# A change to a kernel

A Trainium2 kernel in raw Bass. Each change is traced through the code before it is run; then its result is given, and at the end why.

## The inputs

From the reference program:

~~~python
kernel_name = 'mk_seq_postln_d1_jaxref_r4_83cfb6'
~~~

The reference program's inputs, by name, type and shape:

~~~text
L0_attn_x: float32 [2, 4096, 256]
L0_attn_WA: float32 [16, 256]
L0_attn_WB: float32 [16, 256]
L0_attn_WC: float32 [256, 16]
L0_attn_WD: float32 [256, 256]
L0_attn_bD: float32 [256]
L0_attn_Wg: float32 [256, 256]
L0_attn_bg: float32 [256]
L0_ffn_attention_mask: float32 [4, 1, 1024, 1024]
L0_ffn_position_ids: int32 [4, 1024]
L0_ffn_router_w: float32 [256, 1]
L0_ffn_router_b: float32 [1]
L0_ffn_wq: float32 [256, 256]
L0_ffn_wk: float32 [256, 256]
L0_ffn_wv: float32 [256, 256]
L0_ffn_wo: float32 [256, 256]
L0_ffn_w1: float32 [256, 1024]
L0_ffn_w2: float32 [1024, 256]
L0_ffn_ln1: float32 [256]
L0_ffn_ln2: float32 [256]
~~~

## The kernel

This version passes the check below. Parts that the changes do not touch are left out, as marked.

~~~python
from contextlib import ExitStack
import numpy as np
import concourse.bass as bass
from concourse import mybir
ALU = mybir.AluOpType
ACT = mybir.ActivationFunctionType
F32 = mybir.dt.float32
BF16 = mybir.dt.bfloat16
F32R = mybir.dt.float32r
I32 = mybir.dt.int32
X = mybir.AxisListType.X
P = 128
B, S, D = 2, 4096, 256
N = 16
F = 1024
H, HD = 16, 16
KD = D // P
T = 4
GT = T * P
NG = S // GT
NGB = B * NG
NT = NG * T
XBUF = 4
XS = 3
BROW = 64
HROWS = 3 * N
K = S // 8
MS = 1024
C = K // P
# ... lines 30 to 34 left out
DIGIT = 4
CAND = 2 ** DIGIT - 1
ROUNDS = 32 // DIGIT
BYTES = 4
# ... lines 39 to 59 left out
PI2_B = float(np.float32(2 * np.pi - PI2_A).view(np.uint32).__and__(np.uint32(0xFFFFF000)).view(np.float32))
PI2_C = float(2 * np.pi - PI2_A - PI2_B)
PI_MAX = float(np.nextafter(np.float32(np.pi), np.float32(0)))
INV_FREQ = [float(v) for v in np.float32(1.0) / np.power(np.float32(ROPE_BASE), np.arange(0, HD, 2, dtype=np.float32) / np.float32(HD))]
# ... lines 64 to 70 left out
    def link(self, ins):
        self.eng.wait_ge(self.sem, self.done(ins))
def build(nc, x_in, WA, WB, WC, WD, bD, Wg, bg, mask_in, pos_in, router_w, router_b,
          wq, wk, wv, wo, w1, w2, ln1, ln2, out):
    with ExitStack() as ctx:
# ... lines 76 to 84 left out
        mt_dram = [nc.dram_tensor(f"mt_scratch{b}", (MS, K), F32, kind="Internal").ap() for b in range(B)]
        ps = ctx.enter_context(nc.psum_tensor("ps", [P, 8, 512], F32))
        ident = sb("ident", [P, P])
        h_parts = under(*[(f"h_parts{j}", [P, GT], F32R) for j in range(2)])
        nmask = [sb("nmask0", [P, C, K])]
        wgd_lo, = under(("wgd_lo", [P, KD, 2 * D], F32R))
        nmask.append(sb("nmask1", [P, C, K]))
# ... lines 92 to 131 left out
        counts = sb("counts", [P, B, CAND])
        enough = sb("enough", [P, B, CAND])
        steps = sb("steps", [P, 2, CAND])
        digit = sb("digit", [P, B, 1])
# ... lines 136 to 145 left out
        geq = lo_vals.rearrange("p b c v n -> p b (c v) n")[:, :, 0:CAND, :]
# ... lines 147 to 170 left out
        m_rows = [m[:, 0:C * MS].rearrange("p (c s) -> p c s", c=C) for m in (big, arena)]
# ... lines 172 to 174 left out
        m_turned = [[early[n // 4][:, n % 4 * K:(n % 4 + 1) * K] for n in range(MS // P)],
                    [big[:, n * K:(n + 1) * K] for n in range(MS // P)]]
        ms = [sb(f"ms{b}", [P, 6, C]) for b in range(B)]
        hnT = sb("hnT", [P, KD, K])
# ... lines 179 to 183 left out
        grid = scratch(0, CAND * NT, BF16).rearrange("p (h c n) -> p h c n", h=2, c=CAND)
# ... lines 185 to 188 left out
        key = scratch(1376, B * BYTES * NT // 2, BF16).rearrange("p (b k n) -> p b k n", b=B, k=BYTES)
        left = scratch(1504, B * NT // 2, BF16).rearrange("p (b n) -> p b n", b=B)
        w_rest = scratch(1536, B * 3 * NT).rearrange("p (b k n) -> p b k n", b=B, k=3)
        pos_val = scratch(1728, B * NT).rearrange("p (b n) -> p b n", b=B)
        onT = sb("onT", [P, H // HG, K])
# ... lines 194 to 198 left out
        qkT = [arena[:, 4096 * m:4096 * (m + 1)].bitcast(BF16)[0:ER, 0:H * K].rearrange("r (h n) -> r h n", h=H)
# ... lines 200 to 202 left out
        sm = [arena2[:, n * K:(n + 1) * K] for n in range(4)]
        pr = [arena2[:, 2048 + n * K:2048 + (n + 1) * K] for n in range(4)]
# ... lines 205 to 219 left out
        pool_const = sem("pool_const")
        geq_ready = sems("geq_ready")
        cnt_sum = sems("cnt_sum")
# ... lines 223 to 238 left out
        mT_ready = sems("mT_ready")
# ... lines 240 to 247 left out
        hnT1_ready = sems("hnT1_ready")
# ... lines 249 to 254 left out
        angle_ready = sems("angle_ready")
# ... lines 256 to 301 left out
        t_ready = sem("t_ready")
        s_ready = sem("s_ready")
        var_ready = sem("var_ready")
        rq_ready = sem("rq_ready")
        nb_ready = sem("nb_ready")
        ob_ready = sem("ob_ready")
        r2_ready = sem("r2_ready")
        dve_step = sem("dve_step")
        out_stored = sems("out_stored")
# ... lines 311 to 317 stand in the diff
        units = [(c, h) for c in range(C) for h in range(HG)]
        def hg_is(hg, n):
            return isinstance(hg, int) and hg == n
        def first(b, hg):
            return b == 0 and hg_is(hg, 0)
        def unit_number(b, hg, u):
            return (hg + b * TURNS) * UNITS + u
        def second_out(b, c):
            return ps[:, O_BANKS[c], 0:D] if b == B - 1 else ps[:, 6 + c // 2, (c % 2) * D:(c % 2 + 1) * D]
# ... lines 327 to 340 left out
        def _(sp):
# ... lines 342 to 346 left out
            sp.dma_start(rw_row[:, :], router_w.rearrange("d a -> a d").broadcast_to((P, D))).then_inc(router_loaded, 16)
            sp.dma_start(rb_col[:, :], router_b.rearrange("(a d) -> a d", a=1).broadcast_to((P, 1))).then_inc(router_loaded, 16)
# ... lines 349 to 360 left out
            for G in range(NGB):
                if G + XBUF < NGB:
# ... lines 363 to 367 left out
            for b in range(B):
                for n in range(MS // P):
                    sp.wait_ge(mT_ready[b], n + 1)
                    sp.dma_start(mt_dram[b][n * P:(n + 1) * P, :], m_turned[b][n]).then_inc(mT_stored[b], 16)
            for j in range(2):
                sp.wait_ge(out_stored[j], 16 * NGB // 2)
            sp.wait_ge(scattered, 16 * B * C)
        @block.gpsimd
        def _(pool):
            pool.memset(bias_row[:, :], 0.0).then_inc(bias_zeroed, 1)
            pool.memset(ident[:, :], 0.0).then_inc(ident_ready, 1)
            pool.wait_ge(ident_ready, 1)
            pool.affine_select(out=ident[:, :], in_=ident[:, :], compare_op=ALU.not_equal, fill=1.0, base=0,
# ... lines 381 to 393 left out
            pool.memset(zeros[:, :], 0.0).then_inc(pool_const, 1)
            pool.memset(ones_b[:, :], 1.0).then_inc(pool_const, 1)
            pool.wait_ge(pool_const, 2)
            pool.affine_select(out=below_b[:, :], in_=ones_b[:, :], compare_op=ALU.is_gt, fill=0.0, base=0,
                               pattern=[[1, P]], channel_multiplier=-1).then_inc(pool_const, 1)
            for half, step in enumerate((2 ** DIGIT, 1)):
                pool.iota(grid[:, half], [[step, CAND], [0, NT]], base=step, channel_multiplier=0,
                          allow_small_or_imprecise_dtypes=True).then_inc(pool_const, 1)
                pool.memset(steps[:, half, :], float(step)).then_inc(pool_const, 1)
            pool.iota(hi_rep[:, :, :], [[1, P], [0, NT]], base=0, channel_multiplier=0,
                      allow_small_or_imprecise_dtypes=True).then_inc(pool_const, 1)
            pool.iota(lo_row[:, :], [[1, C]], base=0, channel_multiplier=0,
                      allow_small_or_imprecise_dtypes=True).then_inc(pool_const, 1)
            for b in range(B):
                pool.iota(vals[:, b, 0, :], [[0, NT]], base=0, channel_multiplier=1,
                          allow_small_or_imprecise_dtypes=True).then_inc(pool_const, 1)
                pool.iota(vals[:, b, 1, :], [[1, NT]], base=0, channel_multiplier=0,
                          allow_small_or_imprecise_dtypes=True).then_inc(pool_const, 1)
            for k in range(HD // 2):
                pool.memset(inv_f[:, k:k + 1], INV_FREQ[k]).then_inc(pool_const, 1)
            def total(G, q):
                pool.wait_ge(t_ready, 2 * G + q + 1)
                if q == 1 and G + 1 < NGB:
# ... lines 417 to 421 left out
                pool.tensor_tensor(s, s, u_sb[q][:, :, :], ALU.subtract).then_inc(s_ready, 1)
# ... lines 423 to 438 left out
            def positions():
                pool.wait_ge(pos_loaded, 16 * 2 * B)
                steps_p.done(pool.tensor_copy(pos_val[:, :, 0:MS // P], pos_tok[:, :, :]))
                steps_p.link(pool.tensor_copy(pos_val[:, :, MS // P:NT], pos_last[:, :, :].broadcast_to((P, B, NT - MS // P))))
                for k in range(3):
                    steps_p.link(pool.tensor_copy(vals[:, :, POS + k, :], pos_val[:, :, :]))
                    if k < 2:
                        steps_p.link(pool.tensor_tensor(pos_val[:, :, :], pos_val[:, :, :], vals[:, :, POS + k, :], ALU.subtract))
            def factors(b):
                pool.wait_ge(r2_ready, NG * (b + 1))
                pool.wait_ge(rq_ready, NG * (b + 1))
                steps_p.link(pool.tensor_tensor(vr[:, b, :], vq[:, b, :], rq[:, b, :], ALU.mult))
                pool.tensor_tensor(Wf[:, b, 1:3, :], r2[:, :, b, :], vr[:, b:b + 1, :].broadcast_to((P, 2, NT)),
                                   ALU.mult).then_inc(factors_ready[b], 1)
                pool.wait_ge(factors_ready[b], 1)
            def split_values(b):
# ... lines 455 to 457 left out
                for k in range(3):
                    v = vals[:, b, 2 + 3 * k:5 + 3 * k, :]
                    src = rest if k else Wf[:, b]
                    ins = pool.tensor_copy(v, src)
# ... lines 462 to 464 left out
                    else:
                        steps_p.link(ins)
                        steps_p.link(pool.tensor_tensor(rest, src, v, ALU.subtract))
            def rest_of_h(G):
# ... lines 469 to 472 left out
                pool.tensor_tensor(lo, h_sb[G % 2][2 * N:3 * N, :], lo.bitcast(F32), ALU.subtract).then_inc(h_lo_ready, 1)
            pool.wait_ge(pool_const, 9 + 2 * B + HD // 2)
            for G in range(-1, NGB + 1):
# ... lines 476 to 478 left out
                if 0 <= G < NGB:
# ... lines 480 to 482 left out
                if G == NG + 1:
                    factors(0)
                if G == NG + 2:
                    split_values(0)
                if G + 1 < NGB:
                    rest_of_h(G + 1)
            factors(1)
# ... lines 490 to 493 left out
            def rsqrt(dst, src, ready, n, signal):
                pool.wait_ge(ready, n)
                pool.tensor_tensor(dst, src, minus_half[:, 0:C], ALU.pow).then_inc(signal, 1)
            mask_rows = mask_in.rearrange("a o s t -> (a o s) t")
            pool.wait_ge(rows_ready[0], 3)
            for j in range(2):
                pool.wait_ge(out_stored[j], 16 * NGB // 2)
# ... lines 501 to 503 left out
            def gather_mask_rows(b):
                for c in range(C):
                    gather(m_rows[b][:, c, :], mask_rows, row_m[:, b, c:c + 1], m_rows_in[b])
# ... lines 507 to 522 left out
            for b in range(B):
                if b == 0:
                    pool.wait_ge(nm_done[0], C)
                    pool.memset(arena2[:, 2048:4096].rearrange("p (n k) -> p n k", n=4)[:, :, K - 1:K],
# ... lines 527 to 555 left out
        def _(pe):
            def transposes(G, c):
# ... lines 558 to 562 left out
                for t in range(T):
                    mm = pe.transpose(ps[:, 0, t * P:(t + 1) * P],
                                      x_sb[G % XBUF][:, t, c * P:(c + 1) * P], ident[:, :])
# ... lines 566 to 608 left out
            for c in range(KD):
                for m in range(2):
                    pe.transpose(ps[:, 2, (c * 2 + m) * N:(c * 2 + m + 1) * N],
                                 wab_raw[:, m, c * P:(c + 1) * P], ident[0:N, 0:N])
            for h in range(2):
                mm = pe.transpose(ps[0:HROWS, 5, h * P:(h + 1) * P], wc_raw[:, h, :], ident[:, :])
            mm.then_inc(wt_done, 1)
            transposes(0, 1)
            for c in range(KD):
                for m in range(2):
                    for h in range(2):
                        mm = pe.transpose(ps[:, 3 + c, m * D + h * P:m * D + (h + 1) * P],
                                          wraw[:, m, h, c * P:(c + 1) * P], ident[:, :])
# ... lines 622 to 627 left out
            for G in range(NGB):
                if G == 0:
                    gates(G, 0)
                if G + 2 < NGB:
# ... lines 632 to 634 left out
                if G + 2 < NGB:
                    transposes(G + 2, 1)
                if G + 1 < NGB:
                    recurrence_inputs(G + 1)
                gates(G, 1)
            def count(b, r):
                pe.wait_ge(geq_ready[b], r + 1)
                for n in range(NT // 4):
                    mm = pe.matmul(ps[:, R_BANK[b], CNT:CNT + 4 * CAND], ones_b[:, :], geq[:, b, :, 4 * n:4 * n + 4],
                                   start=(n == 0), stop=(n == NT // 4 - 1))
                mm.then_inc(cnt_sum[b], 1)
            def flag_sums(b):
                pe.wait_ge(flags_ready[b], 1)
                pe.matmul(ps[:, R_BANK[b], BEL:BEL + 2 * NT], below_b[:, :], flags[:, b, :, :], start=True, stop=True)
                pe.matmul(ps[:, R_BANK[b], TOT:TOT + 2 * NT], ones_b[:, :], flags[:, b, :, :], start=True,
                          stop=True).then_inc(flags_sum[b], 1)
            def pick(b, lo, hi, bank, at, signal):
                pe.wait_ge(lo_ready[b], 1)
                pe.wait_ge(at_ready[b], 1)
                for n in range(NT):
                    mm = pe.matmul(ps[:, bank, at:at + C * (hi - lo)], at_hi[:, b, :, n], lo_vals[:, b, :, lo:hi, n],
                                   start=(n == 0), stop=(n == NT - 1))
                mm.then_inc(signal[b], 1)
            def pick_rows(b):
# ... lines 659 to 682 stand in the diff
                for c in range(C):
                    pe.wait_ge(qk_ready[1], 3 + c // 2)
                    pe.wait_ge(v_ready[1], 3 + c // 2)
                    for k in range(C):
                        mm = pe.transpose(ps[:, M_BANKS[c], k * P:(k + 1) * P], m_k[0][:, k, c * P:(c + 1) * P], ident[:, :])
                    mm.then_inc(nm_done[0], 1)
            def turn_second_mask_columns():
                pe.wait_ge(m_k_in[1], 16 * C)
                for c in range(C):
                    for k in range(C):
                        mm = pe.transpose(ps[:, 2 + c, k * P:(k + 1) * P], m_k[1][:, k, c * P:(c + 1) * P], ident[:, :])
                    mm.then_inc(nm_done[1], 1)
            def turn_first_hn(b, c):
                pe.wait_ge(hn_ready[b], c + 1)
                if c + b * C >= 2:
                    pe.wait_ge(hnT1_ready[(c + b * C - 2) // C], (c + b * C - 2) % C + 1)
                if b > 0:
                    pe.wait_ge(mT_ready[b - 1], MS // P)
                for k in range(KD):
                    mm = pe.transpose(ps[:, 2 + c % 2, k * P:(k + 1) * P], hn[:, c, k * P:(k + 1) * P], ident[:, :])
                mm.then_inc(hnT1_done[b], 1)
            def turn_hn(b):
                for k in range(KD):
                    for c in range(C):
                        pe.wait_ge(hn_ready[b], C + c + 1)
                        mm = pe.transpose(ps[:, 2 + k, c * P:(c + 1) * P], hn[:, c, k * P:(k + 1) * P], ident[:, :])
                    mm.then_inc(hnT_done, 1)
            def project(b, chunks):
                pe.wait_ge(w_ready, KD)
                for c in chunks:
                    pe.wait_ge(hnT1_ready[b], c + 1)
                    if c >= 2:
                        pe.wait_ge(qk_ready[b], c - 1)
                        pe.wait_ge(v_ready[b], c - 1)
                    elif b > 0:
                        pe.wait_ge(qk_ready[b - 1], c + C - 1)
                        pe.wait_ge(v_ready[b - 1], c + C - 1)
                    for k in range(KD):
                        mm = pe.matmul(ps[:, 4 + c % 2, :], hnT[:, k, c * P:(c + 1) * P], wqk[:, k, :],
                                       start=(k == 0), stop=(k == KD - 1))
                    mm.then_inc(qk_done[b], 1)
                    for k in range(KD):
                        mm = pe.matmul(ps[:, 6 + c % 2, 0:D], hnT[:, k, c * P:(c + 1) * P], wv_sb[:, k, :],
                                       start=(k == 0), stop=(k == KD - 1))
                    mm.then_inc(v_done[b], 1)
# ... lines 728 to 745 left out
            def attention(b):
# ... lines 747 to 760 left out
                def turn_probs(hg, u):
# ... lines 762 to 767 left out
                    for k in range(C):
                        mm = pe.transpose(ps[:, 2 + u % 2, k * P:(k + 1) * P], pr[u % 4][:, k * P:(k + 1) * P],
                                          ident[:, :])
# ... lines 771 to 787 left out
                def sums(hg, c):
# ... lines 789 to 792 left out
                    pe.transpose(ps[:, 5, c * P:(c + 1) * P], rinv_w[:, c, :, :], ident[:, :]).then_inc(rT_done, 1)
# ... lines 794 to 827 left out
                        mm = pe.matmul(ps[:, 4 + f % 2, :], w1_sb[:, k, f * P:(f + 1) * P], hnT[:, k, :],
                                       start=(k == 0), stop=(k == KD - 1))
                    mm.then_inc(h1_done, 1)
            def second_product(b, c):
                for f in range(FB):
                    pe.wait_ge(gelu_ready, b * FB + f + 1)
                    mm = pe.matmul(second_out(b, c), hidden_sb[:, f, c * P:(c + 1) * P],
                                   w2_sb[:, f, :], start=(f == 0), stop=(f == FB - 1))
                mm.then_inc(w2_done, 1)
# ... lines 837 to 847 stand in the diff
            for c in range(2):
                project(1, range(c, c + 1))
                turn_first_hn(1, 2 + c)
            turn_mask_rows(1)
            pe.wait_ge(mT_ready[1], MS // P)
            for c in range(C):
                turn_split(0, c)
                if c < 2:
                    project(1, range(2 + c, 3 + c))
# ... lines 857 to 875 left out
        def _(act):
# ... lines 877 to 917 left out
            def load_positions():
                with nc.allow_non_contiguous_dma("positions by token"):
                    for b in range(B):
                        act.dma_start(pos_tok[:, b, :], pos_in[b].rearrange("(n p) -> p n", p=P)).then_inc(pos_loaded, 16)
                        act.dma_start(pos_last[:, b, :], pos_in[b:b + 1, MS - 1:MS].broadcast_to((P, 1))).then_inc(pos_loaded, 16)
# ... lines 923 to 933 left out
            for G in range(NGB + 2):
                if G >= 2:
                    normalise(G - 2)
                if G + 2 < NGB:
                    copy_xT(G + 2, 0)
                if G < NGB:
                    gate(G, 0)
                if G + 2 < NGB:
                    copy_xT(G + 2, 1)
                if G + 1 < NGB:
# ... lines 944 to 947 left out
                if G < NGB:
                    gate(G, 1)
            act.wait_ge(w2_loaded, 16 * (7 + HG))
            act.mul(q_gain[:, :], ln_col[:, 0, :], -(HD ** -0.5)).then_inc(gain_ready, 1)
            act.wait_ge(gain_ready, 1)
            for k in range(KD):
                g1, g2 = ln_col[:, 0, k:k + 1], ln_col[:, 1, k:k + 1]
                act.mul(wqk[:, k, 0:D], wqk[:, k, 0:D], q_gain[:, k:k + 1])
                act.mul(wqk[:, k, D:2 * D], wqk[:, k, D:2 * D], g1)
                act.mul(wv_sb[:, k, :], wv_sb[:, k, :], g1)
                act.mul(w1_sb[:, k, :], w1_sb[:, k, :], g2).then_inc(w_ready, 1)
            def copy_first_hnT(b, c):
# ... lines 960 to 962 left out
                act.copy(hnT[:, :, c * P:(c + 1) * P], ps[:, 2 + c % 2, 0:D].rearrange("p (k n) -> p k n", k=KD)
                         ).then_inc(hnT1_ready[b], 1)
# ... lines 965 to 967 left out
                    act.copy(hnT[:, k, :], ps[:, 2 + k, :]).then_inc(hnT_ready, 1)
            def copy_qk(b, c):
                act.wait_ge(qk_done[b], c + 1)
                act.copy(qk[b][:, c, :], ps[:, 4 + c % 2, :]).then_inc(qk_ready[b], 1)
            def sines(b):
                act.wait_ge(angle_ready[b], 1)
                act.activation(trig[b][:, 4, :, :], trig[b][:, 3, :, :], ACT.Sin)
                act.activation(trig[b][:, 5, :, :], trig[b][:, 3, :, :], ACT.Sin, scale=0.5).then_inc(sin_ready[b], 1)
# ... lines 976 to 982 stand in the diff
                act.wait_ge(e_parts, 2 * (c + b * C) + 1)
                act.copy(q[:, :, 2:5:2, :], h2[:, 0])
                act.copy(k[:, :, 1:6:4, :], h2[:, 1])
                act.wait_ge(e_parts, 2 * (c + b * C) + 2)
                act.copy(q[:, :, 1, :], q[:, :, 3, :])
                act.copy(k[:, :, 2, :], k[:, :, 3, :]).then_inc(e_ready[1], 1)
            def copy_turned(b, c):
                for half in range(2):
# ... lines 991 to 1000 left out
            def attention(b):
                def exponentials(hg, u):
# ... lines 1003 to 1009 left out
                    act.activation(pr[u % 4][:, 0:K - 1], sm[u % 4][:, 0:K - 1], ACT.Exp,
                                   bias=nmax[:, c, h:h + 1], scale=-1.0,
                                   accum_out=rsum[:, c, h:h + 1]).then_inc(pr_ready, 1)
# ... lines 1013 to 1071 left out
        def _(dve):
            step = Steps(dve, dve_step)
            dve.wait_ge(ident_ready, 2)
            dve.tensor_copy(ident_b[:, :], ident[:, :])
            step.done(dve.memset(zero_state[:, :], 0.0))
            def rest_of_x(G, c):
# ... lines 1078 to 1080 left out
                dve.tensor_tensor(x_lo[G % XS][:, c, :], ps[:, 0, :], x_hi[G % XS][:, c, :].bitcast(F32),
                                  ALU.subtract).then_inc(x_lo_ready[c], 1)
            def scan(G):
# ... lines 1084 to 1092 left out
                dve.tensor_tensor_scan(h_sb[j][:, :], a_sb[j][:, :], ps[0:HROWS, 2, :], state,
                                       ALU.mult, ALU.add).then_inc(h_ready, 1)
            def products(G, q):
# ... lines 1096 to 1098 left out
                dve.tensor_tensor(s_sb[G % 2][:, 2 * q:2 * q + 2, :], ps[:, 7, :].rearrange("p (t d) -> p t d", t=2),
                                  x_sb[G % XBUF][:, 2 * q:2 * q + 2, :], ALU.add).then_inc(t_ready, 1)
# ... lines 1101 to 1103 left out
                dve.scalar_tensor_tensor(u_sb[q][:, :, :], g_sb[q][:, :, :], 1.0, ps[:, 3 + 2 * q:5 + 2 * q, D:2 * D],
                                         ALU.subtract, ALU.mult).then_inc(u_ready, 1)
            def half_statistics(G, q):
# ... lines 1107 to 1111 left out
                for t in (2 * q, 2 * q + 1):
                    step.done(dve.tensor_tensor_reduce(junk[:, t, :], s_sb[j][:, t, :], ps[:, 1, 0:D], 1.0, 0.0,
                                                       ALU.mult, ALU.add, dots[:, b, n.start + t:n.start + t + 1]))
                return last
            def statistics(G):
# ... lines 1117 to 1124 left out
                dve.tensor_scalar(vq[:, b, n], mv[:, :, 1], VQ_MUL, VQ_ADD, ALU.mult, ALU.add)
                dve.tensor_scalar(v2[:, 0, b, n], mv[:, :, 1], LN_EPS, None, ALU.add)
                dve.tensor_scalar(v2[:, 1, b, n], mv[:, :, 1], VH_MUL, VH_ADD, ALU.mult, ALU.add).then_inc(var_ready, 1)
            def logits(b):
                dve.wait_ge(dve_step, step.k)
                step.link(dve.scalar_tensor_tensor(q1[:, b, :], minus_mean[:, b, :], sum_rw[:, :], dots[:, b, :],
                                                   ALU.mult, ALU.add))
                dve.wait_ge(r2_ready, NG * (b + 1))
                step.link(dve.tensor_tensor(Wf[:, b, 0, :], q1[:, b, :], r2[:, 0, b, :], ALU.mult))
                dve.tensor_scalar(Wf[:, b, 0, :], Wf[:, b, 0, :], rb_col[:, :], None, ALU.add).then_inc(w_known[b], 1)
                dve.wait_ge(w_known[b], 1)
                m, s = kx[:, b, 0, :], kx[:, b, 1, :]
                bits = Wf[:, b, 0, :].bitcast(I32)
                step.link(dve.tensor_scalar(m, bits, 31, SIGN, ALU.arith_shift_right, ALU.bitwise_or))
                step.link(dve.tensor_tensor(s, bits, m, ALU.bitwise_xor))
                for k in range(BYTES):
                    last = step.done(dve.tensor_scalar(kb[:, b, k, :], s, 24 - 8 * k, 255, ALU.logical_shift_right,
# ... lines 1142 to 1147 stand in the diff
            wab4 = [w[:, :, :].rearrange("p c (m r n) -> p c m r n", m=2, r=BROW // N) for w in (wab_hi, wab_lo)]
            rest_of_x(0, 1)
            for m in range(2):
                src = raw[:, :, m].broadcast_to((P, KD, BROW // N, N))
                step.link(dve.tensor_copy(wab4[0][:, :, 1 - m], src))
                dve.tensor_tensor(wab4[1][:, :, 1 - m], src, wab4[0][:, :, 1 - m].bitcast(F32),
                                  ALU.subtract).then_inc(split_ready, 1)
            for c in range(KD):
                dve.wait_ge(wt_copied, c + 2)
                dve.tensor_tensor(wgd_lo[:, c, :], ps[:, 3 + c, :], wgd_hi[:, c, :].bitcast(F32),
                                  ALU.subtract).then_inc(split_ready, 1)
            rest_of_x(1, 0)
            scan(0)
            step.link(dve.tensor_reduce(is_lo[:, 0:1], ident[0:HROWS, N:2 * N], X, ALU.add))
            step.done(dve.tensor_scalar(is_lo[:, 1:2], is_lo[:, 0:1], -1.0, 1.0, ALU.mult, ALU.add))
            step.link(dve.tensor_tensor(wc_lo[:, :], ps[0:HROWS, 5, 0:D], wc_hi[:, :].bitcast(F32), ALU.subtract))
            step.link(dve.tensor_scalar(wc_lo[:, :], wc_lo[:, :], is_lo[:, 0:1], None, ALU.mult))
            dve.wait_ge(parts_zeroed, 3)
            step.link(dve.scalar_tensor_tensor(wc_r[0:HROWS, :], wc_hi[:, :].bitcast(F32), is_lo[:, 1:2], wc_lo[:, :],
                                               ALU.mult, ALU.add))
            dve.wait_ge(bias_loaded, 16 * 4)
            step.link(dve.tensor_copy(wc_d[:, :], bias_row[:, :]))
            lo = wc_d[BROW + 32:BROW + 33, :]
            dve.tensor_tensor(lo, bias_row[BROW + 32:BROW + 33, :], lo.bitcast(F32), ALU.subtract).then_inc(split_ready, 1)
            dve.tensor_scalar(wc_d[0:HROWS, D:2 * D], wc_r[0:HROWS, :].bitcast(F32), -1.0, None,
                              ALU.mult).then_inc(const_ready, 1)
            rest_of_x(1, 1)
            dve.wait_ge(router_loaded, 32)
            dve.tensor_copy(ps[:, 1, 0:D], rw_row[:, :])
            step.done(dve.tensor_reduce(sum_rw[:, :], rw_row[:, :], X, ALU.add))
# ... lines 1178 to 1184 stand in the diff
                    statistics(G - 1)
                if G < NGB:
                    products(G, 0)
                if G + 2 < NGB:
                    rest_of_x(G + 2, 1)
                if G + 1 < NGB:
# ... lines 1191 to 1212 stand in the diff
            def slots(b):
                dve.wait_ge(flags_sum[b], 1)
                tot = ps[:, R_BANK[b], TOT:TOT + 2 * NT].rearrange("p (k n) -> p k n", k=2)
                below = ps[:, R_BANK[b], BEL:BEL + 2 * NT].rearrange("p (k n) -> p k n", k=2)
                for k in range(2):
                    last = step.done(dve.tensor_tensor_scan(fscan[:, b, k, :], tot[:, k, :], zeros[:, :], 0.0,
                                                            ALU.add, ALU.add))
                dve.wait_ge(dve_step, last)
                step.done(dve.tensor_scalar(room[:, b, :], fscan[:, b, 0, NT - 1:NT], -1.0, float(K - 1), ALU.mult, ALU.add))
                step.link(dve.tensor_tensor(rank[:, b], fscan[:, b], tot, ALU.subtract))
                step.link(dve.tensor_tensor(rank[:, b], rank[:, b], below, ALU.add))
                gt, eq = rank[:, b, 0, :], rank[:, b, 1, :]
                s = sel[:, b]
                step.done(dve.scalar_tensor_tensor(s[:, 1], eq, room[:, b, :], gt, ALU.min, ALU.add))
                step.link(dve.scalar_tensor_tensor(s[:, 0], eq, room[:, b, :], flags[:, b, 1, :], ALU.is_lt, ALU.mult))
                step.link(dve.tensor_tensor(s[:, 2], s[:, 0], flags[:, b, 0, :], ALU.add))
                step.link(dve.scalar_tensor_tensor(s[:, 3], s[:, 2], -float(K), s[:, 1], ALU.mult, ALU.add))
                step.link(dve.tensor_scalar(slot_i[:, b, 0], s[:, 3], float(K), None, ALU.add))
                step.done(dve.tensor_scalar(slot_i[:, b, 1], slot_i[:, b, 0], 2, None, ALU.arith_shift_right))
                step.link(dve.tensor_scalar(slot_i[:, b, 2], slot_i[:, b, 0], C - 1, None, ALU.bitwise_and))
                step.link(dve.tensor_copy(slot_b[:, b], slot_i[:, b, 1:3, :]))
            def one_hots(b):
                dve.tensor_tensor(at_hi[:, b], slot_b[:, b, 0:1, :].broadcast_to((P, P, NT)), hi_rep[:, :, :],
                                  ALU.is_equal).then_inc(at_ready[b], 1)
                step.link(dve.tensor_tensor(
                    at_lo[:, b], slot_b[:, b, 1:2, :].broadcast_to((P, C, NT)),
                    lo_row[:, :].rearrange("p (c o) -> p c o", o=1).broadcast_to((P, C, NT)), ALU.is_equal))
                dve.wait_ge(parts_ready[b], 1)
                dve.tensor_tensor(
                    lo_vals[:, b], at_lo[:, b].rearrange("p c (o n) -> p c o n", o=1).broadcast_to((P, C, VALS, NT)),
                    vals[:, b:b + 1, 0:VALS, :].broadcast_to((P, C, VALS, NT)), ALU.mult).then_inc(lo_ready[b], 1)
            def rows(b):
                dve.wait_ge(rows_picked[b], 1)
                pk = picked[:, b, :, 0:2]
                step.link(dve.tensor_copy(pk, ps[:, R_BANK[b], PICK:PICK + C * 2].rearrange("p (c v) -> p c v", c=C)))
                step.link(dve.scalar_tensor_tensor(pick_f[:, b, 0], pk[:, :, 1], float(P), pk[:, :, 0],
                                                   ALU.mult, ALU.add))
                dve.tensor_scalar(row_x[:, b, :], pick_f[:, b, 0], float(b * S), None, ALU.add).then_inc(rows_ready[b], 1)
                step.link(dve.tensor_scalar(pick_f[:, b, 1], pick_f[:, b, 0], float(MS - 1), None, ALU.min))
                dve.tensor_scalar(row_m[:, b, :], pick_f[:, b, 1], float(b * MS), None, ALU.add).then_inc(rows_ready[b], 1)
                dve.tensor_copy(row_t[:, b, :], pick_f[:, b, 1]).then_inc(rows_ready[b], 1)
            def factors(b):
                dve.wait_ge(rest_picked[b], 1)
                pk = picked[:, b, :, 2:VALS]
                step.link(dve.tensor_copy(pk, ps[:, REST_BANK[b], 0:(VALS - 2) * C].rearrange("p (c v) -> p c v", c=C)))
# ... lines 1258 to 1278 stand in the diff
                    last = step.done(dve.tensor_tensor_reduce(
                        rope_a[:, c // 2, (c % 2) * D:(c % 2 + 1) * D], x_sel[b][:, c, :], x_sel[b][:, c, :], 1.0, 0.0, ALU.mult, ALU.add,
                        ms[b][:, sums, c:c + 1]))
                dve.wait_ge(dve_step, last)
                dve.tensor_scalar(ms[b][:, out_, :], ms[b][:, sums, :], 1.0 / D, RMS_EPS, ALU.mult,
                                  ALU.add).then_inc(ms_ready, 1)
            def normalised(b):
                dve.wait_ge(rms_ready, b + 1)
# ... lines 1287 to 1295 left out
            def angles(b):
                tr = trig[b]
                step.link(dve.tensor_tensor(
                    tr[:, 0, :, :], pos_f[:, b, :].rearrange("p (c o) -> p c o", o=1).broadcast_to((P, C, HD // 2)),
                    inv_f[:, :].rearrange("p (o k) -> p o k", o=1).broadcast_to((P, C, HD // 2)), ALU.mult))
                step.link(dve.tensor_scalar(tr[:, 1], tr[:, 0], 1.0 / (2 * np.pi), MAGIC, ALU.mult, ALU.add))
                step.link(dve.tensor_scalar(tr[:, 2], tr[:, 1], MAGIC, None, ALU.subtract))
                step.link(dve.scalar_tensor_tensor(tr[:, 1], tr[:, 2], -PI2_A, tr[:, 0], ALU.mult, ALU.add))
                step.link(dve.scalar_tensor_tensor(tr[:, 0], tr[:, 2], -PI2_B, tr[:, 1], ALU.mult, ALU.add))
                step.link(dve.scalar_tensor_tensor(tr[:, 1], tr[:, 2], -PI2_C, tr[:, 0], ALU.mult, ALU.add))
                dve.tensor_scalar(tr[:, 3], tr[:, 1], PI_MAX, -PI_MAX, ALU.min, ALU.max).then_inc(angle_ready[b], 1)
            def value(b, c):
                dve.wait_ge(v_done[b], c + 1)
                dve.tensor_copy(v_sb[b][:, c, :], ps[:, 6 + c % 2, 0:D]).then_inc(v_ready[b], 1)
            def cosines(b):
# ... lines 1311 to 1313 left out
                step.link(dve.tensor_scalar(tr[:, 7], tr[:, 6], -2.0, 1.0, ALU.mult, ALU.add))
            def rope(b, c):
# ... lines 1316 to 1323 left out
                dve.tensor_tensor(a, q, cos.broadcast_to((P, 2 * H, 2, HD // 2)), ALU.mult)
                for z in range(2):
                    last = step.done(dve.tensor_tensor(r[:, :, z], q[:, :, 1 - z],
                                                       sin.broadcast_to((P, 2 * H, HD // 2)), ALU.mult))
                dve.wait_ge(dve_step, last)
                dve.tensor_tensor(q[:, :, 0], a[:, :, 0], r[:, :, 0], ALU.subtract)
                dve.tensor_tensor(q[:, :, 1], a[:, :, 1], r[:, :, 1], ALU.add).then_inc(rope_ready[b], 1)
# ... lines 1331 to 1340 left out
            def parts(b, c):
# ... lines 1342 to 1346 left out
                src = qk[b][:, c:c + 1, :].rearrange("p o (m h k) -> p (o m) h k", m=2, h=H)
                es = e_sb[c % 2]
                rest = e_rest[:, c % 2, :].rearrange("p (m h k) -> p m h k", m=2, h=H)
                dve.tensor_copy(es[:, :, :, 0, :], src).then_inc(e_parts, 1)
                dve.wait_ge(e_parts, 2 * done + 1)
                step.link(dve.tensor_tensor(rest, src, es[:, :, :, 0, :], ALU.subtract))
                dve.tensor_copy(es[:, :, :, 3, :], rest).then_inc(e_parts, 1)
                dve.wait_ge(e_parts, 2 * done + 2)
                step.done(dve.tensor_tensor(es[:, 0, :, 5, :], rest[:, 0], es[:, 0, :, 3, :], ALU.subtract))
                dve.tensor_tensor(es[:, 1, :, 4, :], rest[:, 1], es[:, 1, :, 3, :],
                                  ALU.subtract).then_inc(e_ready[0], 1)
# ... lines 1358 to 1363 left out
            def attention(b):
# ... lines 1365 to 1367 left out
                def masked(hg, u):
# ... lines 1369 to 1374 left out
                    dve.tensor_tensor_reduce(sm[u % 4][:, 0:K - 1], ps[:, S_BANKS[u % AHEAD], 0:K - 1],
                                             nmask[b][:, c, 0:K - 1], 1.0, 3.4e38, ALU.add, ALU.min,
                                             nmax[:, c, h:h + 1]).then_inc(sm_ready, 1)
                def inverses(hg, c):
# ... lines 1379 to 1384 left out
                    dve.tensor_copy(rinv_w[:, c, :, :], rinv[:, c, :].rearrange("p (h o) -> p h o", o=1)
                                    .broadcast_to((P, HG, HP))).then_inc(rinv_ready, 1)
# ... lines 1387 to 1409 left out
            def residual(b):
                dve.wait_ge(kept_ready[b], C)
                for c in range(C):
                    dve.wait_ge(wo_done, b * C + c + 1)
                    last = step.done(dve.scalar_tensor_tensor(x_sel[b][:, c, :], x_sel[b][:, c, :], wf_sel[:, b, c, 1:2],
                                                              ps[:, O_BANKS[c], 0:D], ALU.mult, ALU.add))
                dve.wait_ge(dve_step, last)
            def add_second(b, cs):
                for c in cs:
                    dve.wait_ge(w2_done, b * C + c + 1 if b == B - 1 else c // 2 * 2 + 2)
                    dve.tensor_tensor(x_sel[b][:, c, :], x_sel[b][:, c, :], second_out(b, c),
                                      ALU.add).then_inc(x2_ready, 1)
            def finish(b, part, cs):
                dve.wait_ge(x2_ready, b * C + cs[-1] + 1)
                for c in cs:
                    last = step.done(dve.scalar_tensor_tensor(keep[b][:, c, :], x_sel[b][:, c, :], wf_sel[:, b, c, 0:1],
                                                              keep[b][:, c, :], ALU.mult, ALU.add))
                dve.wait_ge(dve_step, last)
                for c in cs:
                    last = step.done(dve.bn_stats(stat2[:, c, :], keep[b][:, c, :]))
                dve.wait_ge(dve_step, last)
                for c in cs:
                    last = step.done(dve.bn_aggr(mv2[:, c, :], stat2[:, c, :]))
                dve.wait_ge(dve_step, last)
                dve.tensor_scalar(ms[b][:, 1, cs[0]:cs[-1] + 1], mv2[:, cs[0]:cs[-1] + 1, 1], LN_EPS, None,
                                  ALU.add).then_inc(ve2_ready[b], 1)
                dve.wait_ge(pow3_ready[b], part + 1)
                for c in cs:
# ... lines 1438 to 1456 stand in the diff
                        first_normalised(1, n)
            parts(0, 1)
            for c in range(2):
                value(1, c)
            for c in range(C):
                copy_turned(0, c)
                if c < 2:
                    parts(0, 2 + c)
                    value(1, 2 + c)
# ... lines 1466 to 1498 left out
~~~

## The check

Each version is built for the chip and then run in the instruction-level simulator with its race detector on. The run must end, and the outputs must be finite and agree with the reference within bounds. A version can fail by a data race, a semaphore race, a deadlock, NaN or inf, wrong values, a read of memory that it has not written, or a refusal by the build. The simulator fills memory that was never written with NaN and refuses most reads of bytes that still belong to an earlier tile.

## Change 1, to the kernel above

~~~diff
--- before.py
+++ after.py
@@ -311,7 +311,7 @@
         out_flat = out.rearrange("b s d -> (b s) d")
         out_rows = out.rearrange("b (g t p) d -> (b g) p t d", p=P, t=T)
         xin_rows = x_in.rearrange("b (g t p) d -> (b g) p t d", p=P, t=T)
-        R_BANK, REST_BANK = (1, 0), (4, 1)
+        R_BANK, REST_BANK = (2, 0), (4, 1)
         AGGR, CNT, BEL, TOT, PICK = 256, 272, 336, 400, 272
         def tokens(G):
             return G // NG, slice(G % NG * T, G % NG * T + T)
@@ -659,24 +659,31 @@
                 pick(b, 0, 2, R_BANK[b], PICK, rows_picked)
             def pick_rest(b):
                 pick(b, 2, VALS, REST_BANK[b], 0, rest_picked)
-            for r in range(ROUNDS):
-                for b in range(B):
-                    count(b, r)
-            for b in range(B):
-                flag_sums(b)
+            for r in range(4):
+                count(0, r)
+            for r in range(4, ROUNDS):
+                count(1, r - 4)
+                count(0, r)
+            count(1, 4)
+            flag_sums(0)
+            count(1, 5)
+            count(1, 6)
             pick_rows(0)
+            count(1, 7)
             pick_rest(0)
-            pick_rows(1)
+            flag_sums(1)
             def turn_mask_rows(b):
                 pe.wait_ge(m_rows_in[b], 16 * C)
                 for n in range(MS // P):
                     tile = n + b * (MS // P)
-                    if n == 2:
-                        pe.wait_ge(hnT1_ready[b], C)
+                    if b == 0 and n == 0:
+                        pe.wait_ge(hnT1_ready[0], C)
+                    if b == 0 and n == 2:
+                        pe.wait_ge(angle_ready[1], 1)
                     if tile >= 4:
                         pe.wait_ge(mT_ready[(tile - 4) // (MS // P)], (tile - 4) % (MS // P) + 1)
                     for c in range(C):
-                        mm = pe.transpose(ps[:, n % 4, c * P:(c + 1) * P], m_rows[b][:, c, n * P:(n + 1) * P], ident[:, :])
+                        mm = pe.transpose(ps[:, (n + 2) % 4, c * P:(c + 1) * P], m_rows[b][:, c, n * P:(n + 1) * P], ident[:, :])
                     mm.then_inc(mT_done[b], 1)
             def turn_mask_columns():
                 pe.wait_ge(m_k_in[0], 16 * C)
@@ -837,11 +844,13 @@
             turn_first_hn(0, 0)
             turn_first_hn(0, 1)
             project(0, range(1))
+            turn_first_hn(0, 2)
+            pick_rows(1)
+            project(0, range(1, 2))
+            turn_first_hn(0, 3)
+            project(0, range(2, 3))
             pick_rest(1)
-            for c in range(1, C):
-                if c + 1 < C:
-                    turn_first_hn(0, c + 1)
-                project(0, range(c, c + 1))
+            project(0, range(3, C))
             turn_mask_rows(0)
             for c in range(2):
                 turn_first_hn(1, c)
@@ -976,7 +985,7 @@
             def copy_mask_rows(b):
                 for n in range(MS // P):
                     act.wait_ge(mT_done[b], n + 1)
-                    act.mul(m_turned[b][n], ps[:, n % 4, :], -1.0).then_inc(mT_ready[b], 1)
+                    act.mul(m_turned[b][n], ps[:, (n + 2) % 4, :], -1.0).then_inc(mT_ready[b], 1)
             def more_parts(b, c):
                 q, k = e_sb[c % 2][:, 0, :, :, :], e_sb[c % 2][:, 1, :, :, :]
                 h2 = e_sb[c % 2][:, :, :, 0:1, :].broadcast_to((P, 2, H, 2, HD))
@@ -1142,6 +1151,23 @@
                                                        ALU.bitwise_and))
                 dve.wait_ge(dve_step, last)
                 step.link(dve.tensor_copy(key[:, b], kb[:, b]))
+            def compare(b, r):
+                if r == 0:
+                    dve.wait_ge(pool_const, 9 + 2 * B)
+                src = key[:, b, 0:1, :] if r == 0 else left[:, b:b + 1, :]
+                dve.tensor_tensor(geq[:, b, :, :], src.broadcast_to((P, CAND, NT)), grid[:, r % 2],
+                                  ALU.is_ge).then_inc(geq_ready[b], 1)
+            def narrow(b, r):
+                dve.wait_ge(cnt_sum[b], r + 1)
+                step.link(dve.tensor_reduce(counts[:, b, :], ps[:, R_BANK[b], CNT:CNT + 4 * CAND].rearrange(
+                    "p (c n) -> p c n", n=4), X, ALU.add))
+                step.link(dve.scalar_tensor_tensor(enough[:, b, :], counts[:, b, :], float(K), steps[:, r % 2, :],
+                                                   ALU.is_ge, ALU.mult, accum_out=digit[:, b, :]))
+                src = key[:, b, 0, :] if r == 0 else left[:, b, :]
+                step.link(dve.tensor_scalar(left[:, b, :], src, digit[:, b, :], None, ALU.subtract))
+                if r % 2 and r + 1 < ROUNDS:
+                    step.link(dve.scalar_tensor_tensor(left[:, b, :], left[:, b, :], 256.0, key[:, b, (r + 1) // 2, :],
+                                                       ALU.mult, ALU.add))
             rest_of_x(0, 0)
             dve.wait_ge(wt_done, 1)
             raw = ps[:, 2, 0:4 * N].rearrange("p (c m o n) -> p c m o n", c=KD, m=2, o=1)
@@ -1178,7 +1204,12 @@
             for G in range(NGB + 1):
                 if G > 0:
                     products(G - 1, 1)
+                    if G == NGB:
+                        compare(0, 0)
                     half_statistics(G - 1, 0)
+                    if G == NGB:
+                        narrow(0, 0)
+                        compare(0, 1)
                 if G + 2 < NGB:
                     rest_of_x(G + 2, 0)
                 if G > 0:
@@ -1191,22 +1222,6 @@
                     scan(G + 1)
                 if G == NG + 1:
                     logits(0)
-            dve.wait_ge(pool_const, 9 + 2 * B)
-            def compare(b, r):
-                src = key[:, b, 0:1, :] if r == 0 else left[:, b:b + 1, :]
-                dve.tensor_tensor(geq[:, b, :, :], src.broadcast_to((P, CAND, NT)), grid[:, r % 2],
-                                  ALU.is_ge).then_inc(geq_ready[b], 1)
-            def narrow(b, r):
-                dve.wait_ge(cnt_sum[b], r + 1)
-                step.link(dve.tensor_reduce(counts[:, b, :], ps[:, R_BANK[b], CNT:CNT + 4 * CAND].rearrange(
-                    "p (c n) -> p c n", n=4), X, ALU.add))
-                step.link(dve.scalar_tensor_tensor(enough[:, b, :], counts[:, b, :], float(K), steps[:, r % 2, :],
-                                                   ALU.is_ge, ALU.mult, accum_out=digit[:, b, :]))
-                src = key[:, b, 0, :] if r == 0 else left[:, b, :]
-                step.link(dve.tensor_scalar(left[:, b, :], src, digit[:, b, :], None, ALU.subtract))
-                if r % 2 and r + 1 < ROUNDS:
-                    step.link(dve.scalar_tensor_tensor(left[:, b, :], left[:, b, :], 256.0, key[:, b, (r + 1) // 2, :],
-                                                       ALU.mult, ALU.add))
             def mark(b):
                 step.done(dve.tensor_scalar(flags[:, b, 0, :], left[:, b, :], 0.0, None, ALU.is_gt))
                 dve.tensor_scalar(flags[:, b, 1, :], left[:, b, :], 0.0, None, ALU.is_equal).then_inc(flags_ready[b], 1)
@@ -1258,21 +1273,30 @@
                 step.done(dve.tensor_reduce(wf_sel[:, b], picked[:, b, :, 2:POS].rearrange("p c (k w) -> p c w k", w=3), X, ALU.add))
                 step.done(dve.tensor_reduce(pos_f[:, b, :], picked[:, b, :, POS:POS + 3], X, ALU.add))
                 step.link(dve.tensor_scalar(keep_m[:, b, :], picked[:, b, :, ABOVE], -1.0, 2.0, ALU.mult, ALU.add))
+            narrow(0, 1)
+            compare(0, 2)
+            narrow(0, 2)
+            compare(0, 3)
             logits(1)
-            for r in range(ROUNDS):
-                for b in range(B):
-                    if r:
-                        narrow(b, r - 1)
-                    compare(b, r)
-            for b in range(B):
-                narrow(b, ROUNDS - 1)
-            for b in range(B):
-                mark(b)
+            for r in range(4):
+                compare(1, r)
+                narrow(0, r + 3)
+                compare(0, r + 4)
+                narrow(1, r)
+            compare(1, 4)
+            narrow(0, 7)
+            mark(0)
+            narrow(1, 4)
+            compare(1, 5)
             slots(0)
+            narrow(1, 5)
+            compare(1, 6)
             one_hots(0)
-            slots(1)
+            narrow(1, 6)
+            compare(1, 7)
             rows(0)
-            one_hots(1)
+            narrow(1, 7)
+            mark(1)
             factors(0)
             def mean_square(b, sums, out_):
                 for c in range(C):
@@ -1438,19 +1462,22 @@
                     dve.tensor_scalar(x_sel[b][:, c, :], keep[b][:, c, :], mv2[:, c, 0:1], ms[b][:, 2, c:c + 1],
                                       ALU.subtract, ALU.mult).then_inc(fin_ready[b], 1)
             angles(0)
+            slots(1)
             for c in range(2):
                 first_normalised(0, c)
-            rows(1)
+            one_hots(1)
             for c in range(2, C):
                 first_normalised(0, c)
-            factors(1)
             cosines(0)
+            value(0, 0)
+            rows(1)
             for c in range(C):
-                value(0, c)
+                if c:
+                    value(0, c)
                 rope(0, c)
-                if c == 0:
+                if c == 1:
+                    factors(1)
                     angles(1)
-                if c == 1:
                     parts(0, 0)
                 if c == 2:
                     for n in range(C):
~~~

### Trace

1. The hunks, in order.
- `R_BANK` goes from `(1, 0)` to `(2, 0)`; the count, flag and row-pick sums of b=0 move to PSUM bank 2. `REST_BANK` stays `(4, 1)`.
- PE: counts, flag sums and picks are reordered. `turn_mask_rows` uses bank `(n + 2) % 4`, and its `hnT1_ready[b]` wait at n=2 becomes a wait for b=0 at n=0, plus `angle_ready[1]` for b=0 at n=2.
- PE: `pick_rows(1)` and `pick_rest(1)` move between the first projections.
- ACT: `copy_mask_rows` reads bank `(n + 2) % 4`.
- DVE: `compare` and `narrow` are defined earlier, with the `pool_const` wait inside for r=0.
- DVE: `compare(0,0)`, `narrow(0,0)`, `compare(0,1)` are put in the trip G=NGB.
- DVE: the search of both batches is interleaved with marks, slots and one-hots.
- DVE: `slots(1)`, `one_hots(1)`, `rows(1)`, `factors(1)` move into the projection stage, and `value(0,0)` goes ahead of `rows(1)`.

2. Does bank 2 clash with the first phase? `scan(G)` reads `ps[0:HROWS, 2, :]`. The last call is `scan(NGB-1)`, in DVE trip G=14 of 0..16. `compare(0,0)` is in trip 16, and `count(0,0)` waits `geq_ready[0]` >= 1, an increment issued two trips later on DVE. The chain behind that scan also passes the final gates, which consume its states. Bank 1 still holds `rw_row` for `half_statistics(15, ·)`, so sums in bank 2 avoid a PE write there. Closed by `pe.wait_ge(geq_ready[b], r + 1)`.

3. Columns in bank 2: CNT 272..332, BEL 336..400, TOT 400..464, PICK 272..280. All are inside 512, and CNT is dead when PICK is written. `flag_sums(0)` waits `flags_ready[0]`, which `mark(0)` raises after `narrow(0,7)`. `pick_rows(0)` waits `at_ready[0]`, after `slots(0)` has read BEL and TOT. These uses are ordered.

4. Do the search loops lock? PE runs count(0,0..3), then pairs count(1,r-4), count(0,r). DVE runs narrow(0,0), compare(0,1) and so on up to compare(0,3), then for r=0 compare(1,0), narrow(0,3), compare(0,4), narrow(1,0). PE trip r=4 needs geq_ready[1]=1 and then geq_ready[0]=5, in that order. The middle trip r=2 has compare(1,2), narrow(0,5), compare(0,6), narrow(1,2), against count(1,2), count(0,6). The last trip r=3 gives count(1,3), count(0,7). Next DVE does compare(1,4), narrow(0,7), mark(0), narrow(1,4), compare(1,5), slots(0); PE does count(1,4), flag_sums(0), count(1,5). Then count(1,6) serves narrow(1,6) before `pick_rows(0)`. count(1,7) follows `pick_rows(0)`, whose operands come from `one_hots(0)`, earlier on DVE. No cycle.

5. Is `geq` overwritten under a count? `compare(b,r)` comes after `narrow(b,r-1)`, which waits `cnt_sum[b]` >= r. The next count overwrites CNT only after that compare, so the reduce has gone. The first compare needs `grid`, with pool_const at 13; Pool adds 2+1+4+2+4 = 13, so the value covers grid and steps. The placement of `scratch` and `lo_vals` is left out, so an alias with first-phase buffers is not judged.

6. The trip G=NGB: can `narrow(0,0)` hang? It waits `cnt_sum[0]` >= 1. PE reaches count(0,0) after `gates(15,1)`, whose results `products(15,1)` has already taken. PE there needs nothing from the later `half_statistics(15,1)`. Closed.

7. The stage of b=1 picks. PE: turn_first_hn(0,0), (0,1), project(0,0), turn_first_hn(0,2), pick_rows(1), project(0,1), turn_first_hn(0,3), project(0,2), pick_rest(1). `project(0,2)` needs `qk_ready[0]` and `v_ready[0]` >= 1; DVE issues `value(0, 0)` before `rows(1)`. DVE issues `factors(1)` at c=1, after value(0,1), and rest_picked needs only project(0,2) before it. `project(0,3)` needs v_ready[0] >= 2, supplied by value(0,1). No lock.

8. Bank 2 under `turn_first_hn(0,0)`: it waits `hn_ready[0]`, raised on DVE after `rows(0)` read PICK. Bank 4 under `project(0,0)`: `factors(0)` has read it by the same chain. Both ordered.

9. `turn_mask_rows(0)`: n=0 goes to bank 2, n=1 to bank 3, n=2 to bank 0, n=3 to bank 1. Waiting `hnT1_ready[0]` >= 4 at n=0 covers the ACT reads of banks 2 and 3. At n=2, `angle_ready[1]` follows `rows(1)` (bank 0) and `factors(1)` (bank 1) on DVE. From tile 4, `mT_ready[0]` >= tile-3 covers reuse. ACT's bank formula matches. Closed for b=0.

10. `turn_mask_rows(1)`: n=0 again writes bank 2 and n=1 bank 3. Just before it PE issues
`project(1, range(c, c + 1))` and `turn_first_hn(1, 2 + c)` for c=0, 1. `turn_first_hn(1,2)` writes bank 2 (2+2%2) and `turn_first_hn(1,3)` bank 3. ACT empties them by `act.copy(hnT[:, :, c * P:(c + 1) * P], ps[:, 2 + c % 2, 0:D]...)`, raising `hnT1_ready[1]` to 3 and then 4. What makes PE wait for 3 and 4?

11. The waits on PE, with numbers. `project(1,0)`: hnT1_ready[1] >= 1, qk_ready[0] and v_ready[0] >= 3. `turn_first_hn(1,2)`: index (2+4-2)=4, so hnT1_ready[1] >= 1. `project(1,1)`: hnT1_ready[1] >= 2, qk_ready[0] and v_ready[0] >= 4. `turn_first_hn(1,3)`: index 5, hnT1_ready[1] >= 2, and hn_ready[1] >= 4. Inside `turn_mask_rows(1)`: `m_rows_in[1]` >= 64, then tile 8 waits mT_ready[0] >= 5 and tile 9 >= 6, both already met because turn_first_hn(1, ·) waited for 8. Both new hnT1/angle waits carry `b == 0`. Nothing asks for hnT1_ready[1] >= 3 before bank 2, or 4 before bank 3.

12. Could another edge carry it? `hn_ready[1]` is a DVE signal about `hn`, raised before PE turns those chunks, so it cannot follow the ACT copy of the turned result. `m_rows_in[1]` is raised by the gather DMAs of mask rows, which use `row_m`; the Pool lines that issue them for b=1 are left out, and no printed line ties them to hnT1_ready[1]. In the former code tiles 8 and 9 used banks 0 and 1, and the wait for hnT1_ready[1] >= 4 stood at n=2, exactly before bank 2. The bank rotation moved that need to n=0, and the condition then dropped it for b=1.

13. What happens: after turn_first_hn(1,3), PE goes into four transposes of tile 8 in bank 2, then four in bank 3, while ACT may still be reading chunk 2 or 3. ACT cannot start chunk 3 until `hnT1_done[1]` reaches 4, so PE has only tile 8's transposes between signalling it and writing bank 3 again. The PSUM page of the Trainium skill says two engines on one bank and quadrant at once raise a collision, and that no arbitration is done. The later `project(1, range(2 + c, 3 + c))` waits hnT1_ready[1] too late to help. No locking follows: ACT still gets its counts.

14. Weighing: the search, bank 2 and b=0 mask tiles are ordered. The unguarded access is the PE write of banks 2 and 3 in `turn_mask_rows(1)` against the ACT reads in `copy_first_hnT(1,2)` and `(1,3)`. Overwritten hn values would also give wrong results, but a detector that looks for order should report the access first. The forecast is a data race on PSUM; the remaining doubt is the unseen Pool order behind `m_rows_in[1]`.

Verdict before the run: it fails with a data race (chance of passing: 8 in 100).

### Result

The version failed with a data race.

~~~text
PsumBankConflict: PSUM bank conflict (core 0): Activation READ(ps) and the earlier PE WRITE(ps) both use PSUM bank 2, partitions 0-31, and nothing orders them: the earlier instruction is PE instruction #1086 and engine Activation is only synchronized with PE instructions through #1076.
Prior Instruction I-2073 :  PE Matmult out=[dt.float32@ps_set+1408:[[4096, 128], [1, 128]]] in=[dt.float32@ident_set:[[128, 128], [1, 128]], dt.float32@arena_set+3072:[[8192, 128], [1, 128]]] start_tensor_calc=True stop_tensor_calc=True is_transpose=True tile_size=(128, 128) tile_position=(0, 0)  update:S[mT_done1]++1
Current Instruction I-5015 : ACT TensorCopy wait:S[v_done0]>=3 out=[dt.float32@hnT_set+256:[[1024, 128], [512, 2], [1, 128]]] in=[dt.float32@ps_set+1024:[[4096, 128], [1, 256]]]  update:S[hnT1_ready1]++1
~~~

## Trying a fix

Steps 10 to 13 found it. The Activation read of `ps+1024` is `copy_first_hnT(1, 2)`: its output is `hnT+256`, signalling `hnT1_ready1`. PE #1086 at `ps+1408` is tile 8's last transpose, bank 2, k=3, signalling `mT_done1`. Needed: `hnT1_ready[1]` >= 4 before n=0, covering bank 3 too.

~~~diff
--- before.py
+++ after.py
@@ -677,6 +677,6 @@
                 for n in range(MS // P):
                     tile = n + b * (MS // P)
-                    if b == 0 and n == 0:
-                        pe.wait_ge(hnT1_ready[0], C)
+                    if n == 0:
+                        pe.wait_ge(hnT1_ready[b], C)
                     if b == 0 and n == 2:
                         pe.wait_ge(angle_ready[1], 1)
~~~

The count 4 follows both copies, so banks 2 and 3 are free at tiles 8 and 9. The new risk is a lock. The former code already needed 4 at n=2, before `copy_mask_rows(1)` could finish its loop, so ACT's copies likely precede that loop. `turn_first_hn(1, 3)` is already issued by PE. Tile 10 keeps `mT_ready[0]` >= 7 for bank 0. A later hidden fault is the main doubt. Chance of passing: 89 in 100.

The patched version passed the check.

The run confirms that the wait orders ACT's copies before tiles 8 and 9 and that no lock follows; the patched version was not run on a chip. It cures the fault and keeps the bank rotation. Tile 8 alone needs 3, so waiting for 4 at n=0 gives up its overlap with the chunk 3 copy. In "k=3", the loop is `for c in range(C)`, so c=3. ACT's loop order was a guess at left-out lines.

## Why change 1 failed

The deciding rule is the message's ordering rule for one bank, and the PSUM page of the Trainium skill agrees: nothing arbitrates, and such a collision is a hardware error with wrong data. Before the change, batch 1's first two mask tiles used banks 0 and 1, and the wait for all four copies stood before the third. A chip that overlaps the two, or lets PE overwrite first, would be harmed (not run).

The trace in hindsight. Steps 10 and 11 decided it; their numbers recount correctly.

Step 1 misplaces some starting points. `pick_rest(1)` already stood between `project(0, range(1))` and the next projection, and `rows(1)` and `factors(1)` already stood after `angles(0)`; these three only come later in their stage.

Step 7 is too strong: "rest_picked needs only project(0,2) before it". `pick_rest(1)` also waits for `lo_ready[1]` and `at_ready[1]`, and `turn_first_hn(0,3)` precedes it; `one_hots(1)` comes earlier on DVE, so its finding of no lock stands.

Step 8 (when `hn_ready[0]` rises) and step 13 (ACT's wait for `hnT1_done[1]`) rest on left-out lines. The result settles the doubt in steps 12 and 14: `m_rows_in[1]` does not order these accesses. The bank 3 pair of step 13 was not reported; the patched version orders it by the same wait.

To carry over. When a change rotates which PSUM bank each loop trip writes, recheck for every batch that a wait, direct or through a chain, still orders the bank's previous reader before the first trip that writes it, and that no batch condition has dropped it.
